# A change to a kernel

A Trainium2 kernel in raw Bass. Each change is traced through the code before it is run; then its result is given, and at the end why.

## The inputs

The reference program's inputs, by name, type and shape:

~~~text
L0_attn_x: float32 [16, 256, 128]
L0_attn_W_qkv: float32 [128, 384]
L0_attn_b_qkv: float32 [384]
L0_attn_W_out: float32 [128, 128]
L0_attn_b_out: float32 [128]
L0_ffn_ln1_g: float32 [128]
L0_ffn_ln1_b: float32 [128]
L0_ffn_attn_w: float32 [128, 128]
L0_ffn_ln2_g: float32 [128]
L0_ffn_ln2_b: float32 [128]
L0_ffn_gate_w: float32 [8, 128]
L0_ffn_gate_proj: float32 [8, 512, 128]
L0_ffn_up_proj: float32 [8, 512, 128]
L0_ffn_down_proj: float32 [8, 128, 512]
~~~

## The kernel

This version passes the check below. Parts that the changes do not touch are left out, as marked.

~~~python
import concourse.bass as bass
import concourse.mybir as mybir
from contextlib import ExitStack
import numpy as np
F32 = mybir.dt.float32
F32R = mybir.dt.float32r
BF16 = mybir.dt.bfloat16
I32 = mybir.dt.int32
U32 = mybir.dt.uint32
ALU = mybir.AluOpType
ACT = mybir.ActivationFunctionType
AX = mybir.AxisListType
B, S, D = 16, 256, 128
P = 128
NT = S // P
T = B * S
E, TOPK, INTER = 8, 2, 512
NC = INTER // P
EPS = 1e-5
# ... lines 20 to 45 stand in the diff
BQ, BK, BV, G1, B1, G2, B2 = range(256, 263)
NPAR_A = 263
WVT, WO, BOUT, AW, GW = 263, 391, 519, 647, 775
NPAR = 783
C_ID, C_TRI, C_ONE, C_IOTA8, C_BASE, C_SLOT, C_CUM = 0, 128, 256, 384, 392, 400, 424
NCON = C_CUM + E * E
def constants():
    c = np.zeros((P, NCON), np.float32)
    c[:, C_ID:C_ID + P] = np.eye(P)
    c[:, C_TRI:C_TRI + P] = np.triu(np.ones((P, P)), 1)
# ... lines 56 to 62 stand in the diff
    p = np.arange(P)[:, None, None]
    b, t = np.divmod(np.arange(TOKEN_TILES)[None, :, None], NT)
    d = ((b * P + p) * NT + t) * TOPK + np.arange(TOPK)[None, None, :]
    fill = Y_ROWS + np.arange(P)[:, None]
    return np.concatenate([d.reshape(P, -1), fill], axis=1).astype(np.int32)
NDST = TOKEN_TILES * TOPK + 1
RING = 4
# ... lines 70 to 75 stand in the diff
    w_v = weights.rearrange("p (j n) -> p j n", j=3)
    out_v = out.rearrange("b (p t) d -> b p (t d)", p=P)
    expert_rows = nc.dram_tensor("expert_rows", [X_ROWS, ROW], F32, kind="Internal").ap()
    moe_rows = nc.dram_tensor("moe_rows", [Y_ROWS, D], F32, kind="Internal").ap()
    moe_v = moe_rows.rearrange("(b p t k) d -> b p (t k d)", p=P, k=TOPK, t=NT)
    with ExitStack() as ctx:
        def sb(name, shape, dt=F32):
            return ctx.enter_context(nc.sbuf_tensor(name, shape, dt))
        def ring(name, shape, dt=F32, n=2):
            return [sb(f"{name}{i}", shape, dt) for i in range(n)]
        def sem(name):
            return ctx.enter_context(nc.semaphore(name))
        params = sb("params", [P, NPAR])
        const = sb("const", [P, NCON])
        dests = sb("dests", [P, NDST], I32)
# ... lines 91 to 94 left out
        bv_wide = sb("bv_wide", [P, P])
        b1_wide = sb("b1_wide", [P, P])
        b2_wide = sb("b2_wide", [P, P])
        minus_mean = sb("minus_mean", [P, P])
# ... lines 99 to 111 left out
        rows = sb("rows", [P, TOKEN_TILES, TOPK, ROW])
# ... lines 113 to 140 left out
        base = sb("base", [P, E])
# ... lines 142 to 147 left out
        cnt_i = sb("cnt_i", [1, E], I32)
        full_i = sb("full_i", [1, E], I32)
        cumm = sb("cumm", [1, E, E])
        cfull = sb("cfull", [1, E])
        cum = sb("cum", [1, E])
        named = sb("named", [1, E + 1])
        cnamed = sb("cnamed", [1, E])
        taken = sb("taken", [1, E + 1])
        step_e = sb("step_e", [1, E])
        done = sb("done", [1, LAST_SLOTS, E])
        donet = sb("donet", [1, LAST_SLOTS, E])
# ... lines 159 to 186 stand in the diff
        var3 = ring("var3", [P, GT])
        rs3 = ring("rs3", [P, GT])
        shift3 = ring("shift3", [P, GT])
        xs_flat = xs[:, :, :, :].rearrange("p b t d -> p (b t d)")
        xs_tile = lambda g: xs[:, g // NT, g % NT, :]
        banks = [ctx.enter_context(nc.psum_tensor(f"bank{i}", [P, 512], F32)) for i in range(8)]
        side = lambda b: 1 if b % 2 and b < 2 * FILL else 0
        in_qp, in_s, in_vo = [banks[1], banks[0]], [banks[3], banks[2]], [banks[5], banks[4]]
        in_nr = banks[7]
# ... lines 196 to 202 left out
        in_r = lambda g: (in_nr if g >= FILL - 2 else banks[6])[:, NT * A_COLS:]
# ... lines 204 to 206 left out
        in_a = lambda b: in_nr if b % 2 else banks[6] if b // 2 < FILL - 2 else banks[4] if b // 2 == FILL - 2 else banks[5]
        ps_a = lambda b: in_a(b)[:, 0:NT * A_COLS].rearrange("p (t c) -> p t c", t=NT)
        def tiles(g):
            return slice(GT * g, GT * g + GT)
        FREE = LAST_FROM
# ... lines 212 to 220 stand in the diff
                 "bsplit_zero bias_ready bq_ready wide_ready g1aw_done c_ps wa_done waT_ps waT_sb gate_ps wa_ready b2g_done "
                 "vo_ones dest_ready half_ready "
                 "k_ps q_sb v_ps v_sb s_ps max_done prob_done pT_ps pT_sb "
                 "o_ps rinv_done y_done st0_done mv0_done v0_done r0_done "
                 "sd0_done ratio_done lift_done shift0_done x1_done n1T_ps n1T_sb "
                 "a_ps h_done st2_done mv2_done v2_done r2_done c_shift_done "
                 "za_done zb_done zc_done lg_done "
# ... lines 228 to 240 stand in the diff
            return per * (i // n + 1)
        def at(q, r, first=0):
            g, left = divmod(q - r - CHUNKS // 2, CHUNKS)
            return g if left == 0 and first <= g < GROUPS else None
        def second(q, r):
            g = at(q, r)
            return g if g is not None and g >= FILL else None
# ... lines 248 to 254 stand in the diff
                lo, hi = X_LOADS[i]
                sp.dma_start(xs[:, lo:hi, :, :], x[:, lo:hi, :, :]).then_inc(x_in[i], 16)
            def load_xt(g):
                if g >= NXT:
                    sp.wait_ge(sm["v_ps"], 2 * (g - NXT) + 2)
                sp.dma_start(xT[g % NXT][:, :, :], xt[:, 2 * g:2 * g + 2, :]).then_inc(xt_in[g % NXT], 16)
            sp.dma_start(params[:, 0:NPAR_A], par[:, 0:NPAR_A]).then_inc(sm["para_in"], 16)
            def load_piece(i):
                if i >= NWR:
                    sp.wait_ge(sm["wlo_done" if i % 2 else "wlo2_done"], (i - NWR) // 2 + 1)
                sp.dma_start(w_raw[i % NWR], w_v[:, 0:2, i * WP:(i + 1) * WP]).then_inc(w_in[i % NWR], 16)
            load_xt(0)
            sp.dma_start(params[:, NPAR_A:NPAR], par[:, NPAR_A:NPAR]).then_inc(sm["par_in"], 16)
            sp.dma_start(const[:, :], con).then_inc(sm["con_in"], 16)
# ... lines 269 to 272 left out
            sp.dma_start(dests[:, :], dst).then_inc(sm["dst_in"], 16)
# ... lines 274 to 281 left out
            for i in range(12, B):
# ... lines 283 to 285 left out
            sp.wait_ge(sm["wlo_done"], B // 2)
            sp.wait_ge(sm["wlo2_done"], B // 2)
            for i in range(4):
# ... lines 289 to 298 stand in the diff
                if q == STEADY + 4:
                    load_x(4)
                for e in range(E):
# ... lines 302 to 324 stand in the diff
                if b >= YR:
                    sp.wait_ge(sm["z_done"], b - YR + 1)
                sp.dma_start(yin[b][:, :, :, :].rearrange("p t k d -> p (t k d)"), moe_v[b]
                             ).then_inc(y_in[b % YR], 16)
            for b in range(B):
                sp.wait_ge(sm["o_done"], NT * b + NT)
                sp.dma_start(out_v[b], xs[:, b, :, :].rearrange("p t d -> p (t d)")).then_inc(o_sent, 16)
            sp.wait_ge(o_sent, 16 * B)
        @block.tensor
        def _(pe):
            mm = nc.tensor.matmul
# ... lines 336 to 339 left out
            def qk(b):
                pe.wait_ge(xt_in[b // 2 % NXT], turn(b // 2, NXT))
                if b >= 2:
                    pe.wait_ge(sm["pT_sb"], b - 1 if b < 2 * FILL else b)
# ... lines 344 to 346 left out
                mm(ps_k(b), params[:, WK:WK + D], xt_of(b), start=True, stop=True).then_inc(sm["k_ps"], 1)
            def values(b):
# ... lines 349 to 353 left out
                if b >= 2:
                    pe.wait_ge(sm["y_done"], NT * (b - 1 if b < 2 * FILL else b))
                if b > 2 * FILL:
                    pe.wait_ge(sm["zb_done"], b - 2 if b % 2 else b - 3)
                mm(ps_v(b), ones[:, :], bias_split[:, :, :], start=True, stop=False)
                for t in range(NT):
                    last = mm(ps_v(b)[:, t, :], xt_of(b)[:, tok(t)], wvo[:, :], start=False, stop=(t == NT - 1))
                last.then_inc(sm["v_ps"], 1)
            def scores(b):
                pe.wait_ge(sm["q_sb"], 2 * b + 2)
                if b >= 2:
                    pe.wait_ge(sm["prob_done"], NT * (b - 1 if b < 2 * FILL else b))
                for t in range(NT):
                    last = mm(ps_s(b)[:, t * S:(t + 1) * S], qT[b % 2][:, tok(t)], kT[b % 2][:, :], start=True, stop=True)
                last.then_inc(sm["s_ps"], 1)
            def turn_prob(b):
                pe.wait_ge(sm["prob_done"], NT * b + NT)
                for kt in range(NT):
                    for t in range(NT):
                        last = nc.tensor.transpose(ps_p(b)[:, kt * S + t * P:kt * S + (t + 1) * P],
                                                   prob[b % 2][:, t, kt * P:(kt + 1) * P], ident)
                last.then_inc(sm["pT_ps"], 1)
            def context(b):
                pe.wait_ge(sm["pT_sb"], b + 1)
                pe.wait_ge(sm["v_sb"], b + 1)
                for t in range(NT):
                    for kt in range(NT):
                        last = mm(ps_o(b)[:, t, :], probT[b % 2][:, kt, tok(t)],
                                  vo[b % 2][:, kt, 0:D + 1], start=(kt == 0), stop=(kt == NT - 1))
                last.then_inc(sm["o_ps"], 1)
            def turn_n1(g):
                if g == 0:
                    pe.wait_ge(sm["wa_ready"], 1)
                elif g <= FILL - 2:
                    pe.wait_ge(sm["zb_done"], 2 * g)
                else:
                    pe.wait_ge(sm["base_done"], g)
                for j in range(GT):
                    pe.wait_ge(sm["x1_done"], GT * g + j + 1)
                    last = nc.tensor.transpose(ps_n[:, tok(j)], xs_tile(GT * g + j), ident)
                last.then_inc(sm["n1T_ps"], 1)
            def attn_w(b):
# ... lines 396 to 399 left out
                if b % 2 == 0 and g >= FILL - 2:
                    pe.wait_ge(sm["y_done"], NT * min(2 * max(g, FILL - 1) + (3 if g >= FILL - 1 else 2), B))
                for t in range(NT):
                    last = mm(ps_a(b)[:, t, :], nT[:, tok(b % 2 * NT + t)], wa[:, :], start=True, stop=True)
                last.then_inc(sm["a_ps"], 1)
            def rank(g):
# ... lines 406 to 408 left out
                pe.wait_ge(sm["zb_done"], 2 * g + 2)
                mm(ps_rt(g), tri[:, :], m[:, :, :], start=True, stop=False)
                for u in range(GT):
# ... lines 412 to 475 stand in the diff
                    pe.wait_ge(sm["tn_done"], i + 1)
                    if i == 0:
                        pe.wait_ge(sm["base_done"], FILL - 2)
                    else:
                        pe.wait_ge(sm["t32_done"], i)
                    nc.tensor.transpose(ps_x, tn[i % 2][:, :], ident).then_inc(sm["xr_ps"], 1)
# ... lines 482 to 629 left out
        def _(act):
            A = nc.scalar.activation
# ... lines 632 to 636 left out
            def query_key(b):
# ... lines 638 to 640 left out
                A(qT[b % 2][:, :], ps_q(b), ACT.Identity, bias=bq_s[:, :], scale=QSCALE).then_inc(sm["q_sb"], 1)
                A(kT[b % 2][:, :], ps_k(b), ACT.Identity, bias=col(BK)).then_inc(sm["q_sb"], 1)
            def values(b):
# ... lines 644 to 648 left out
                A(vo[b % 2][:, :, 0:D], ps_v(b), ACT.Copy).then_inc(sm["v_sb"], 1)
# ... lines 650 to 656 left out
            def prob_turned(b):
# ... lines 658 to 660 left out
                A(flat(probT[b % 2][:, :, :]), ps_p(b), ACT.Copy).then_inc(sm["pT_sb"], 1)
# ... lines 662 to 667 left out
            def n1_turned(g):
# ... lines 669 to 671 left out
                A(nT[:, :], ps_n, ACT.Copy).then_inc(sm["n1T_sb"], 1)
            def second_copy(g):
                act.wait_ge(sm["h_done"], tiles(g).stop)
                A(rows[:, tiles(g), 1, 0:D], rows[:, tiles(g), 0, 0:D], ACT.Copy).then_inc(sm["dup_done"], 1)
            def gap_exp(g):
                act.wait_ge(sm["gap_done"], g + 1)
                if g >= 2:
                    act.wait_ge(sm["wts_done"], 2 * (g - 1))
# ... lines 680 to 699 stand in the diff
                        act.wait_ge(sm["ga_done"], i - 1)
                    A(th[i % 2][:, :], ps_g(i)[:, :], ACT.Tanh, scale=0.5).then_inc(sm["th_done"], 1)
                i = tile(q, 0)
                if i is not None:
                    act.wait_ge(xr_in[i % RING], turn(i))
                    if i >= 2:
# ... lines 706 to 717 stand in the diff
                    gap_exp(g)
                g = at(q, 12, FILL - 1)
# ... lines 720 to 722 left out
                g = at(q, 13, FILL - 1)
                if g is not None:
                    n1_turned(g)
            def late(q):
                g = at(q, 0, FILL + 1)
# ... lines 728 to 750 left out
                if g is not None:
                    prob_turned(2 * g + 1)
# ... lines 753 to 759 stand in the diff
            query_key(1)
            cast(0)
# ... lines 762 to 764 left out
            A(wa_T[:, :], banks[6][:, 0:D], ACT.Copy).then_inc(sm["waT_sb"], 1)
# ... lines 766 to 850 left out
            for g in range(GROUPS):
                act.wait_ge(sm["shift3_done"], g + 1)
                act.wait_ge(sm["rs3_done"], g + 1)
                for j in range(GT):
                    b, t = 2 * g + j // NT, j % NT
                    A(xs[:, b, t, :], ps_z(b)[:, t, :], ACT.Identity,
                      bias=shift3[g % 2][:, j:j + 1], scale=rs3[g % 2][:, j:j + 1]).then_inc(sm["o_done"], 1)
        @block.vector
        def _(dve):
            V = nc.vector
            dve.wait_ge(sm["para_in"], 16)
            V.tensor_copy(bv_wide[:, :], params[:, BV:BV + 1].to_broadcast([P, P])).then_inc(sm["wide_ready"], 1)
            V.tensor_scalar(b1_wide[:, :], params[:, B1:B1 + 1].to_broadcast([P, P]), 1.0 / D, None, ALU.mult
                            ).then_inc(sm["wide_ready"], 1)
            V.tensor_copy(b2_wide[:, :], params[:, B2:B2 + 1].to_broadcast([P, P])).then_inc(sm["wide_ready"], 1)
            V.memset(minus_mean[:, :], -1.0 / D).then_inc(sm["wide_ready"], 1)
# ... lines 867 to 883 left out
            V.tensor_tensor(rest[0][:, :], bias[:, :], part_hi[:, :], ALU.subtract).then_inc(sm["bias_done"], 1)
# ... lines 885 to 892 left out
            V.tensor_tensor(rest[1][:, :], rest[0][:, :], part_mid[:, :], ALU.subtract).then_inc(sm["bias_done"], 1)
# ... lines 894 to 897 left out
            V.tensor_tensor(wa[:, 0:D], g1_aw[:, :], banks[4][:, 0:D], ALU.add).then_inc(sm["wa_done"], 1)
            V.tensor_tensor(wa[:, D:D + E], g2_gw[:, :], banks[4][:, D:D + E], ALU.add).then_inc(sm["wa_done"], 1)
            V.tensor_copy(b2_gate[:, :], banks[4][:, D + E:D + 2 * E]).then_inc(sm["b2g_done"], 1)
# ... lines 901 to 903 left out
            V.tensor_copy(base[:, :], const[:, C_BASE:C_BASE + E]).then_inc(sm["base_init"], 1)
            V.memset(named[:, :], 0.0).then_inc(sm["named_init"], 1)
            V.memset(cnamed[:, :], 0.0).then_inc(sm["named_init"], 1)
# ... lines 907 to 914 stand in the diff
                if b >= 2:
                    dve.wait_ge(sm["prob_done"], NT * (b - 1))
                V.tensor_reduce(negmax[b % 2][:, :], ps_s(b).rearrange("p (t k) -> p t k", t=NT), AX.X, ALU.max,
                                negate=True).then_inc(sm["max_done"], 1)
            def residual(b):
# ... lines 920 to 924 left out
                for t in range(NT):
                    V.scalar_tensor_tensor(xs[:, b, t, :], ps_o(b)[:, t, 0:D], rinv[b % 2][:, t:t + 1],
                                           xs[:, b, t, :], ALU.mult, ALU.add).then_inc(sm["y_done"], 1)
                for t in range(NT):
                    dve.wait_ge(sm["y_done"], NT * b + t + 1)
# ... lines 930 to 940 left out
            def x1_scale(g):
# ... lines 942 to 944 left out
                V.tensor_tensor(lift[:, :], sd0[:, 1, :], mv0[g % 2][:, :, 0], ALU.subtract).then_inc(sm["lift_done"], 1)
# ... lines 946 to 993 left out
            def choose(g):
# ... lines 995 to 999 left out
                V.tensor_tensor(gap[g % 2][:, :], top[:, :, 1], top[:, :, 0], ALU.subtract).then_inc(sm["gap_done"], 1)
# ... lines 1001 to 1010 left out
            def places(g):
# ... lines 1012 to 1021 left out
                V.tensor_tensor(base[:, :], ps_t(g), base[:, :], ALU.add).then_inc(sm["base_done"], 1)
                dve.wait_ge(sm["exp2_done"], g + 1)
                V.reciprocal(rows[:, tiles(g), 0, C_W], exp2[:, :]).then_inc(sm["wts_done"], 1)
# ... lines 1025 to 1027 left out
                                    ).then_inc(sm["place_done"], 1)
                dve.wait_ge(sm["wts_done"], 2 * g + 1)
                V.tensor_tensor(rows[:, tiles(g), 1, C_W], rows[:, tiles(g), 0, C_W], ex[g % 2][:, :], ALU.mult
# ... lines 1031 to 1046 stand in the diff
                                const[0:1, C_CUM:C_CUM + E * E].rearrange("p (a b) -> p a b", a=E), ALU.mult
                                ).then_inc(sm["plan_step"], 1)
                V.tensor_tensor(step_e[:, :], named[:, 1:E + 1], full_i[:, :], ALU.subtract).then_inc(sm["plan_step"], 1)
                dve.wait_ge(sm["plan_step"], at + 3)
                V.tensor_reduce(cfull[:, :], cumm[:, :, :], AX.X, ALU.add).then_inc(sm["plan_step"], 1)
                dve.wait_ge(sm["plan_step"], at + 5)
                V.tensor_tensor(cum[:, :], cfull[:, :], cnamed[:, :], ALU.subtract).then_inc(sm["plan_step"], 1)
                dve.wait_ge(sm["plan_step"], at + 6)
                V.tensor_tensor(done[:, 0:n, :], cum[:, :].unsqueeze(1).to_broadcast([1, n, E]),
                                const[0:1, C_SLOT:C_SLOT + n].unsqueeze(2).to_broadcast([1, n, E]),
                                ALU.is_le).then_inc(sm["plan_step"], 1)
                dve.wait_ge(sm["plan_step"], at + 7)
                V.scalar_tensor_tensor(donet[:, 0:n, :], step_e[:, :].unsqueeze(1).to_broadcast([1, n, E]), float(REGION),
                                       done[:, 0:n, :], ALU.add, ALU.mult).then_inc(sm["plan_step"], 1)
                V.tensor_reduce(eidx[:, 0:n], done[:, 0:n, :], AX.X, ALU.add).then_inc(sm["plan_step"], 1)
                dve.wait_ge(sm["plan_step"], at + 8)
                V.tensor_reduce(past[:, 0:n], donet[:, 0:n, :], AX.X, ALU.add).then_inc(sm["plan_step"], 1)
                dve.wait_ge(sm["plan_step"], at + 9)
                V.tensor_scalar(woff[:, first:first + n], eidx[:, 0:n], float(E - 1), float(INTER), ALU.min, ALU.mult
                                ).then_inc(sm["plan_done"], 1)
                dve.wait_ge(sm["plan_step"], at + 10)
                V.scalar_tensor_tensor(ereg[:, 0:n], past[:, 0:n], named[0:1, 0:1], const[0:1, C_SLOT:C_SLOT + n],
                                       ALU.add, ALU.add).then_inc(sm["plan_step"], 1)
                dve.wait_ge(sm["plan_step"], at + 11)
                V.tensor_scalar(rowoff[:, first:first + n], ereg[:, 0:n], float(PAD_ROW), None, ALU.min
# ... lines 1072 to 1100 stand in the diff
                    dve.wait_ge(sm["u_ps"], i + 1)
                    V.tensor_tensor(hid[i % 2][:, :], hid[i % 2][:, :], ps_u(i)[:, :], ALU.mult
                                    ).then_inc(sm["hid_done"], 1)
            def early(q):
# ... lines 1105 to 1108 left out
                g = at(q, 2, FILL + 1)
# ... lines 1110 to 1127 left out
            def late(q):
# ... lines 1129 to 1132 left out
                if g is not None:
                    choose(g)
                g = at(q, 19)
# ... lines 1136 to 1142 stand in the diff
            dve.wait_ge(sm["dst_in"], 16)
# ... lines 1144 to 1152 stand in the diff
            split(0)
            split(2)
            split(4)
# ... lines 1156 to 1187 left out
            variances(2)
            choose(1)
# ... lines 1190 to 1196 stand in the diff
            residual(8)
            hidden(4)
# ... lines 1199 to 1202 left out
            largest(10)
            variances(4)
            logits(2)
# ... lines 1206 to 1212 stand in the diff
                    early(q)
                    experts(q)
                late(q)
# ... lines 1216 to 1221 left out
            for b in range(B):
# ... lines 1223 to 1240 left out
            last_shift(GROUPS - 1)
        @block.gpsimd
        def _(pool):
            G = nc.gpsimd
            pool.wait_ge(sm["half_ready"], 1)
            last_row = pool.to_reg(Y_ROWS - 1)
            def send(g, i, k):
                G.indirect_dma_start(
                    out=expert_rows[:, :],
# ... lines 1250 to 1256 stand in the diff
                        out=moe_rows[:, :],
                        out_offset=bass.IndirectOffsetOnAxis(ap=xrow[i % XR][:, C_DST:C_DST + 1].bitcast(I32), axis=0),
                        in_=ysb[i % RING][:, :], in_offset=None, bounds_check=last_row, oob_is_err=False
                    ).then_inc(y_sent[i % RING], 16)
                i = tile(q, 0)
                if i is not None and i < 2 * TOKEN_TILES:
                    pool.wait_ge(sm["h_done"], i // 2 + 1)
                    pool.wait_ge(sm["n1T_ps"], i // (2 * GT) + 1)
                    at_cols = slice(i % 2 * RES, i % 2 * RES + RES)
                    G.tensor_tensor(xs_tile(i // 2)[:, at_cols], xs_tile(i // 2)[:, at_cols], rows[:, i // 2, 0, at_cols],
# ... lines 1267 to 1289 left out
            def second_root(g):
# ... lines 1291 to 1295 left out
                G.tensor_tensor(r2[g % 2][:, :], v2[g % 2][:, :], mhalf[:, 0:GT], ALU.pow
                                ).then_inc(sm["r2_done"], 1)
            def late(q):
# ... lines 1299 to 1302 left out
                g = at(q, 15)
                if g is not None:
# ... lines 1305 to 1312 stand in the diff
            split(5)
            split(7)
# ... lines 1315 to 1333 left out
            for g in range(GROUPS):
# ... lines 1335 to 1339 left out
                if g < GROUPS // 2:
                    b = 8 + 2 * g
                    pool.wait_ge(y_in[b % YR], turn(b, YR))
# ... lines 1343 to 1370 left out
~~~

## The check

Each version is built for the chip and then run in the instruction-level simulator with its race detector on. The run must end, and the outputs must be finite and agree with the reference within bounds. A version can fail by a data race, a semaphore race, a deadlock, NaN or inf, wrong values, a read of memory that it has not written, or a refusal by the build. The simulator fills memory that was never written with NaN and refuses most reads of bytes that still belong to an earlier tile. The race detector takes semaphore waits and drains, with what follows from them, as order. Queue order serves between TensorE's matmuls and transposes, except in the row-tile case below; on another engine it does not order a compute instruction's write after an earlier compute instruction's read, whatever the distance. It also counts as data races, when nothing orders them, two engines on one PSUM bank and 32-partition quadrant, reads included; two matmuls from different row tiles of one tiling mode into one bank and quadrant; and two Pool instructions in which different Q7 cores both read or both write the same 16 partitions, the cores being counted from each operand's start partition. A wait on an engine's compute instruction covers its earlier compute instructions. Most reads of SBUF or PSUM bytes last written under another tensor's name are refused, padding included.

## Change 1, to the kernel above

~~~diff
--- before.py
+++ after.py
@@ -20,26 +20,30 @@
 QSCALE = float(D) ** -0.5
 C_SHIFT, C_R, C_W, C_DST = D, D + 1, D + 2, D + 3
 ROW = D + 4
-REGION = T + P
+ROWS2 = 2 * P
+REGION = T + ROWS2
 PAD_ROW = E * REGION
-X_ROWS = PAD_ROW + P
+X_ROWS = PAD_ROW + ROWS2
 Y_ROWS = T * TOPK
-MOE_TILES = T * TOPK // P + E - 1
+PAIRS = T * TOPK // ROWS2 + E - 1
+MOE_TILES = 2 * PAIRS
 TOKEN_TILES = T // P
 RES = D // 2
 A_COLS = D + 2 * E
 GROUPS = B // 2
 GT = 2 * NT
 CHUNKS = 8
-SLOTS = 8
+SLOTS = 4
 LAST = GROUPS - 1
-LAST_FROM = SLOTS * (LAST - 1)
-LAST_SLOTS = MOE_TILES - LAST_FROM
+PLAN_FROM = 2
+LAST_PAIR = SLOTS * (LAST - PLAN_FROM)
+LAST_FROM = 2 * LAST_PAIR
+LAST_SLOTS = PAIRS - LAST_PAIR
 FILL = 5
 STEADY = CHUNKS * FILL
-TILE_FROM = STEADY
+TILE_FROM = STEADY + CHUNKS
 def plan_of(i):
-    return min(i // SLOTS + 1, LAST)
+    return min(i // (2 * SLOTS) + PLAN_FROM, LAST)
 X_LOADS = [(0, 2), (2, 4), (4, 8), (8, 12), (12, 16)]
 X_LOAD_OF = {b: i for i, (lo, hi) in enumerate(X_LOADS) for b in range(lo, hi)}
 WQ, WK = 0, 128
@@ -56,7 +60,7 @@
     c[:, C_ONE:C_ONE + P] = 1.0
     c[:, C_IOTA8:C_IOTA8 + E] = np.arange(E)
     c[:, C_BASE:C_BASE + E] = np.arange(E) * REGION
-    c[:, C_SLOT:C_SLOT + LAST_SLOTS] = np.arange(LAST_SLOTS) * P
+    c[:, C_SLOT:C_SLOT + LAST_SLOTS] = np.arange(LAST_SLOTS) * ROWS2
     c[:, C_CUM:C_CUM + E * E] = np.tril(np.ones((E, E))).reshape(-1)
     return c
 def destinations():
@@ -70,6 +74,7 @@
 YR = 8
 NWR = 12
 NWD = 8
+NWN = 4
 NXT = 3
 XR = 12
 def block_kernel(nc, x, xt, par, con, dst, weights, out):
@@ -159,28 +164,26 @@
         eidx = sb("eidx", [1, LAST_SLOTS])
         past = sb("past", [1, LAST_SLOTS])
         ereg = sb("ereg", [1, LAST_SLOTS])
-        woff = sb("woff", [1, MOE_TILES], I32)
-        rowoff = sb("rowoff", [1, MOE_TILES], I32)
+        woff = sb("woff", [1, PAIRS], I32)
+        rowoff = sb("rowoff", [1, PAIRS], I32)
         fill_at = sb("fill_at", [1, E], I32)
-        fill = sb("fill", [P, ROW])
+        fill = sb("fill", [P, 2, ROW])
         NW = E * INTER
         WP = NW // B
-        w_hi = sb("w_hi", [P, 2, NW], F32R)
-        w_lo = sb("w_lo", [P, 2, NW], F32R)
+        w_split = sb("w_split", [P, B, 2, 2, WP], F32R)
+        w_flat = w_split[:, :, :, :, :].rearrange("p i l j n -> p (i l j n)").bitcast(F32).rearrange("p (n f) -> p n f", f=4)
+        w_now = ring("w_now", [P, 2, 2, WP], F32R, n=NWN)
         wd = sb("wd", [P, NW])
-        w_raw = [wd[:, k * 2 * WP:(k + 1) * 2 * WP].rearrange("p (j n) -> p j n", j=2) for k in range(NWD)] + [
-            a[:, :, :] for a in ring("w_raw", [P, 2, WP], n=NWR - NWD)]
-        xrow = ring("xrow", [P, ROW], n=XR)
-        tn = ring("tn", [P, D])
-        t32 = ring("t32", [P, P])
-        t_hi = ring("t_hi", [P, P], F32R)
-        t_lo = ring("t_lo", [P, P], F32R)
         th = ring("th", [P, INTER])
         hid = ring("hid", [P, INTER])
-        hidT = ring("hidT", [P, INTER])
+        w_raw = [wd[:, k * 2 * WP:(k + 1) * 2 * WP].rearrange("p (j n) -> p j n", j=2) for k in range(NWD)] + [
+            a[:, :].rearrange("p (j n) -> p j n", j=2) for a in th + hid]
+        xrow = ring("xrow", [P, ROW], n=XR)
+        tn, t32 = [b2_wide, minus_mean], [bv_wide, b1_wide]
+        t_hi = ring("t_hi", [P, ROWS2], F32R)
+        t_lo = ring("t_lo", [P, ROWS2], F32R)
         ysb = ring("ysb", [P, D], n=RING)
-        YB = NT * TOPK * D
-        yin = [w_lo[:, b * YB // NW, b * YB % NW:b * YB % NW + YB].bitcast(F32).rearrange(
+        yin = [w_split[:, b, 1, :, :].rearrange("p j n -> p (j n)").bitcast(F32).rearrange(
             "p (t k d) -> p t k d", t=NT, k=TOPK) for b in range(B)]
         st3 = sb("st3", [P, GT, 6])
         mv3 = ring("mv3", [P, GT, 2])
@@ -212,9 +215,8 @@
         two = lambda i: 1 if i >= FREE and i % 2 else 0
         ps_g = lambda i: banks[two(i)]
         ps_u = lambda i: banks[2 + two(i)]
-        ps_h = lambda i: banks[4 + two(i)]
+        ps_y = lambda i: banks[4 + (1 if i >= FREE and i // 2 % 2 else 0)][:, 0:2 * D].rearrange("p (t d) -> p t d", t=2)
         ps_x = banks[6][:, 0:P]
-        ps_y = banks[6][:, P:2 * P]
         ps_z = lambda b: banks[b % 8][:, 0:NT * D].rearrange("p (t d) -> p t d", t=NT)
         ident = const[:, C_ID:C_ID + P]
         names = ("para_in par_in con_in dst_in wd_in cast_done wvo_ps wvo_copied biasv_ps bias_done "
@@ -228,13 +230,13 @@
                  "top_done topi_done onehot_done member_zero member_done gap_done ex_done exp2_done wts_done "
                  "t_ps slots_done picked_done place_done base_done base_init res_done named_init "
                  "plan_step ends_done plan_done fill_ready fill_done dup_done cr_done whi_done wlo_done wlo2_done "
-                 "tn_done xr_ps t32_done thi_done tlo_done g_ps u_ps th_done ga_done hid_done hT_ps hT_sb y_ps ysb_done "
+                 "tn_done xr_ps t32_done thi_done tlo_done g_ps u_ps th_done ga_done hid_done y_ps ysb_done "
                  "yadd_done z_done st3_done mv3_done var3_done rs3_done shift3_done o_done").split()
         sm = {n: sem(n) for n in names}
         def sems(name, n=2):
             return [sem(f"{name}{i}") for i in range(n)]
         xt_in, x_in = sems("xt_in", NXT), sems("x_in", len(X_LOADS))
-        w_in, sent = sems("w_in", NWR), sems("sent", GROUPS)
+        w_in, wn_in, sent = sems("w_in", NWR), sems("wn_in", NWN), sems("sent", GROUPS)
         xr_in, y_sent, y_in, o_sent = sems("xr_in", RING), sems("y_sent", RING), sems("y_in", YR), sem("o_sent")
         block = ctx.enter_context(nc.Block())
         def turn(i, n=RING, per=16):
@@ -248,7 +250,7 @@
         def tile(q, stage):
             i = q - TILE_FROM - stage
             return i if 0 <= i < MOE_TILES else None
-        ALL = TILE_FROM + MOE_TILES + 7
+        ALL = TILE_FROM + MOE_TILES + 8
         @block.sync
         def _(sp):
             def load_x(i):
@@ -289,10 +291,11 @@
                 cs = slice(i * NW // 4, (i + 1) * NW // 4)
                 sp.dma_start(wd[:, cs], w_v[:, 2, cs]).then_inc(sm["wd_in"], 16)
             sp.wait_ge(sm["fill_ready"], 3)
-            sp.dma_start(expert_rows[PAD_ROW:PAD_ROW + P, :], fill[:, :]).then_inc(sm["fill_done"], 16)
+            two_of = lambda rows: rows.rearrange("(p two) d -> p two d", two=2)
+            sp.dma_start(two_of(expert_rows[PAD_ROW:PAD_ROW + ROWS2, :]), fill[:, :, :]).then_inc(sm["fill_done"], 16)
             load_xt(5)
             FILL_FROM = CHUNKS * LAST + 25
-            for q in range(TILE_FROM - 2, ALL):
+            for q in range(STEADY - 3, ALL):
                 g = at(q, -7)
                 if g is not None:
                     load_xt(g)
@@ -302,23 +305,31 @@
                     if q == FILL_FROM + e // 2:
                         if e == 0:
                             sp.wait_ge(sm["ends_done"], 1)
-                        end = sp.value_load(fill_at[0:1, e:e + 1], min_val=0, max_val=X_ROWS - P)
-                        sp.dma_start(expert_rows[bass.ds(end, P), :], fill[:, :]).then_inc(sm["fill_done"], 16)
-                i = tile(q, -2)
+                        end = sp.value_load(fill_at[0:1, e:e + 1], min_val=0, max_val=X_ROWS - ROWS2)
+                        sp.dma_start(two_of(expert_rows[bass.ds(end, ROWS2), :]), fill[:, :, :]).then_inc(sm["fill_done"], 16)
+                i = tile(q, 1)
+                if i is not None:
+                    half = sp.value_load(woff[0:1, i // 2:i // 2 + 1], min_val=0, max_val=(E - 1) * INTER)
+                    if i >= NWN:
+                        sp.wait_ge(sm["u_ps"], i - NWN + 1)
+                    sp.dma_start(w_now[i % NWN][:, :, :, :].rearrange("p l j n -> p (l j n)").bitcast(F32),
+                                 w_flat[:, bass.ds(half + i % 2 * WP, WP), :].rearrange("p n f -> p (n f)")
+                                 ).then_inc(wn_in[i % NWN], 16)
+                i = tile(q, -3)
                 if i is not None:
                     k = plan_of(i)
-                    if i % SLOTS == 0 and i <= LAST_FROM:
-                        for g in range(k + 1) if k == 1 else (k,):
+                    if i % (2 * SLOTS) == 0 and i <= LAST_FROM:
+                        for g in range(k + 1) if k == PLAN_FROM else (k,):
                             sp.wait_ge(sent[g], 16 * GT * TOPK)
-                        sp.wait_ge(sm["plan_done"], 2 * k)
+                        sp.wait_ge(sm["plan_done"], 2 * (k - PLAN_FROM + 1))
                     if i == LAST_FROM:
                         sp.wait_ge(sm["fill_done"], 16 * (E + 1))
-                    at_row = sp.value_load(rowoff[0:1, i:i + 1], min_val=0, max_val=X_ROWS - P)
+                    at_row = sp.value_load(rowoff[0:1, i // 2:i // 2 + 1], min_val=0, max_val=X_ROWS - ROWS2)
                     if i >= RING:
                         sp.wait_ge(sm["tn_done"], i - RING + 1)
                     if i >= XR:
                         sp.wait_ge(y_sent[i % RING], turn(i - XR))
-                    sp.dma_start(xrow[i % XR][:, :], expert_rows[bass.ds(at_row, P), :]).then_inc(xr_in[i % RING], 16)
+                    sp.dma_start(xrow[i % XR][:, :], expert_rows[i % 2 * P:, :][bass.ds(at_row, P), :]).then_inc(xr_in[i % RING], 16)
             for r in range(RING):
                 sp.wait_ge(y_sent[r], 16 * len(range(r, MOE_TILES, RING)))
             for b in range(B):
@@ -412,64 +423,52 @@
                     last = mm(ps_rt(g)[:, u + 1:, :], ones[:, :], m[:, u:u + 1, :].to_broadcast([P, GT - u, E]),
                               start=False, stop=(u == GT - 1))
                 last.then_inc(sm["t_ps"], 1)
-            gate_reg = pe.alloc_register("gate_at")
             down_reg = pe.alloc_register("down_at")
             def at_weights(reg):
                 return pe.snap(reg).with_bounds(min_val=0, max_val=(E - 1) * INTER)
-            def gate_up(w, j, bank, i2):
-                mm(bank[:, :], t_hi[i2][:, :], w_hi[:, j, w], start=True, stop=False)
-                mm(bank[:, :], t_hi[i2][:, :], w_lo[:, j, w], start=False, stop=False)
-                return mm(bank[:, :], t_lo[i2][:, :], w_hi[:, j, w], start=False, stop=True)
+            def gate_up(j, bank, i):
+                w, hi, lo = w_now[i % NWN], t_hi[i // 2 % 2], t_lo[i // 2 % 2]
+                for c in range(2):
+                    to, cs = bank[:, c * ROWS2:(c + 1) * ROWS2], slice(c * P, (c + 1) * P)
+                    mm(to, w[:, 0, j, cs], hi[:, :], start=True, stop=False)
+                    mm(to, w[:, 1, j, cs], hi[:, :], start=False, stop=False)
+                    last = mm(to, w[:, 0, j, cs], lo[:, :], start=False, stop=True)
+                return last
             def experts(q):
-                i = tile(q, 3)
+                i = tile(q, 4)
                 if i is not None:
-                    w_gate = at_weights(gate_reg)
                     if i == 0:
-                        pe.wait_ge(sm["wlo_done"], B // 2)
-                        pe.wait_ge(sm["wlo2_done"], B // 2)
                         pe.wait_ge(sm["pT_sb"], 2 * FILL)
                         pe.wait_ge(sm["prob_done"], 2 * FILL * NT)
-                    pe.wait_ge(sm["tlo_done"], i + 1)
+                    if i % 2 == 0:
+                        pe.wait_ge(sm["tlo_done"], i + 2)
+                    pe.wait_ge(wn_in[i % NWN], turn(i, NWN))
                     two_ago = i - 2 if i >= FREE + 2 else i - 1
                     if two_ago >= 0:
                         pe.wait_ge(sm["ga_done"], two_ago + 1)
-                    gate_up(bass.ds(w_gate, INTER), 0, ps_g(i), i % 2).then_inc(sm["g_ps"], 1)
+                    gate_up(0, ps_g(i), i).then_inc(sm["g_ps"], 1)
                     if two_ago >= 0:
                         pe.wait_ge(sm["hid_done"], two_ago + 1)
-                    gate_up(bass.ds(w_gate, INTER), 1, ps_u(i), i % 2).then_inc(sm["u_ps"], 1)
-                i = tile(q, 2)
-                if i is not None:
-                    if i % SLOTS == 0 and i <= LAST_FROM:
-                        pe.wait_ge(sm["plan_done"], 2 * plan_of(i))
-                    pe.reg_load(gate_reg, woff[0:1, i:i + 1])
+                    gate_up(1, ps_u(i), i).then_inc(sm["u_ps"], 1)
                 i = tile(q, 5)
                 if i is not None:
-                    pe.reg_load(down_reg, woff[0:1, i:i + 1])
-                i = tile(q, 4)
-                if i is not None:
-                    pe.wait_ge(sm["hid_done"], i + 1)
-                    if i == 0:
-                        pe.wait_ge(sm["y_done"], 2 * FILL * NT)
-                        pe.wait_ge(sm["zb_done"], 2 * (FILL - 2) + 1)
-                    two_ago = i - 2 if i >= FREE + 2 else i - 1
-                    if two_ago >= 0:
-                        pe.wait_ge(sm["hT_sb"], two_ago + 1)
-                    for c in range(NC):
-                        last = nc.tensor.transpose(ps_h(i)[:, c * P:(c + 1) * P],
-                                                   hid[i % 2][:, c * P:(c + 1) * P], ident)
-                    last.then_inc(sm["hT_ps"], 1)
-                i = tile(q, 5)
-                if i is not None:
+                    if i % (2 * SLOTS) == 0 and i <= LAST_FROM:
+                        pe.wait_ge(sm["plan_done"], 2 * (plan_of(i) - PLAN_FROM + 1))
+                    if i % 2 == 0:
+                        pe.reg_load(down_reg, woff[0:1, i // 2:i // 2 + 1])
                     w = at_weights(down_reg)
                     if i == 0:
                         pe.wait_ge(sm["wd_in"], 64)
-                    pe.wait_ge(sm["hT_sb"], i + 1)
-                    if i >= 1:
-                        pe.wait_ge(sm["ysb_done"], i)
-                    pe.wait_ge(sm["t32_done"], min(i + 4, MOE_TILES))
-                    for c in range(NC):
-                        last = mm(ps_y, hidT[i % 2][:, c * P:(c + 1) * P],
-                                  wd[:, bass.ds(w + c * P, P)], start=(c == 0), stop=(c == NC - 1))
+                        pe.wait_ge(sm["y_done"], 2 * FILL * NT)
+                        pe.wait_ge(sm["zb_done"], 2 * (FILL - 2) + 1)
+                    pe.wait_ge(sm["hid_done"], i + 1)
+                    if i % 2 == 0 and i >= 2:
+                        pe.wait_ge(sm["ysb_done"], i - 2 if i >= FREE + 4 else i)
+                    for t in range(2):
+                        for c in range(2):
+                            last = mm(ps_y(i)[:, t, :], hid[i % 2][:, c * ROWS2 + t * P:c * ROWS2 + (t + 1) * P],
+                                      wd[:, bass.ds(w + (i % 2 * 2 + c) * P, P)],
+                                      start=(i % 2 == 0 and c == 0), stop=(i % 2 == 1 and c == 1))
                     last.then_inc(sm["y_ps"], 1)
                 i = tile(q, 1)
                 if i is not None:
@@ -680,20 +679,20 @@
                 A(ex[g % 2][:, :], gap[g % 2][:, :], ACT.Exp).then_inc(sm["ex_done"], 1)
             def experts(q):
                 i = tile(q, 6)
-                if i is not None:
+                if i is not None and i % 2:
                     act.wait_ge(sm["y_ps"], i + 1)
-                    act.wait_ge(sm["xr_ps"], min(i + 5, MOE_TILES))
-                    if i >= RING:
-                        act.wait_ge(y_sent[i % RING], turn(i) - 16)
-                    A(ysb[i % RING][:, :], ps_y, ACT.Copy, scale=xrow[i % XR][:, C_W:C_W + 1]
-                      ).then_inc(sm["ysb_done"], 1)
+                    for k in (i - 1, i):
+                        if k >= RING:
+                            act.wait_ge(y_sent[k % RING], turn(k) - 16)
+                        A(ysb[k % RING][:, :], ps_y(k)[:, k % 2, :], ACT.Copy, scale=xrow[k % XR][:, C_W:C_W + 1]
+                          ).then_inc(sm["ysb_done"], 1)
                 i = tile(q, 2)
                 if i is not None:
                     act.wait_ge(sm["xr_ps"], i + 1)
                     if i >= 2:
                         act.wait_ge(sm["tlo_done"], i - 1)
                     A(t32[i % 2][:, :], ps_x, ACT.Identity, bias=col(B2), scale=col(G2)).then_inc(sm["t32_done"], 1)
-                i = tile(q, 3)
+                i = tile(q, 4)
                 if i is not None:
                     act.wait_ge(sm["g_ps"], i + 1)
                     if i >= 2:
@@ -706,12 +705,6 @@
                         act.wait_ge(sm["xr_ps"], i - 1)
                     A(tn[i % 2][:, :], xrow[i % XR][:, 0:D], ACT.Identity, bias=xrow[i % XR][:, C_SHIFT:C_SHIFT + 1],
                       scale=xrow[i % XR][:, C_R:C_R + 1]).then_inc(sm["tn_done"], 1)
-                i = tile(q, 4)
-                if i is not None:
-                    act.wait_ge(sm["hT_ps"], i + 1)
-                    if i >= 2:
-                        act.wait_ge(sm["y_ps"], i - 1)
-                    A(hidT[i % 2][:, :], ps_h(i)[:, :], ACT.Copy).then_inc(sm["hT_sb"], 1)
             def early(q):
                 g = at(q, 18)
                 if g is not None:
@@ -753,7 +746,7 @@
                     values(2 * g + 1)
             def cast(i):
                 act.wait_ge(w_in[i % NWR], turn(i, NWR))
-                A(w_hi[:, :, i * WP:(i + 1) * WP], w_raw[i % NWR], ACT.Copy).then_inc(sm["whi_done"], 1)
+                A(w_split[:, i, 0, :, :], w_raw[i % NWR], ACT.Copy).then_inc(sm["whi_done"], 1)
             query_key(0)
             act.wait_ge(sm["wvo_ps"], 1)
             A(wvo[:, :], banks[6][:, 0:D], ACT.Copy).then_inc(sm["wvo_copied"], 1)
@@ -907,8 +900,7 @@
             V.memset(taken[:, :], 0.0).then_inc(sm["named_init"], 1)
             def split(i):
                 dve.wait_ge(sm["whi_done"], i + 1)
-                cs = slice(i * WP, (i + 1) * WP)
-                V.tensor_tensor(w_lo[:, :, cs], w_raw[i % NWR], w_hi[:, :, cs].bitcast(F32),
+                V.tensor_tensor(w_split[:, i, 1, :, :], w_raw[i % NWR], w_split[:, i, 0, :, :].bitcast(F32),
                                 ALU.subtract).then_inc(sm["wlo2_done"], 1)
             def largest(b):
                 dve.wait_ge(sm["s_ps"], b + 1)
@@ -1031,16 +1023,16 @@
                                 ).then_inc(sm["wts_done"], 1)
             PLAN = 13
             def plan_tiles(g):
-                at = PLAN * (g - 1)
+                at = PLAN * (g - PLAN_FROM)
                 last = g == LAST
-                n, first = (LAST_SLOTS, LAST_FROM) if last else (SLOTS, SLOTS * (g - 1))
+                n, first = (LAST_SLOTS, LAST_PAIR) if last else (SLOTS, SLOTS * (g - PLAN_FROM))
                 dve.wait_ge(sm["base_done"], g + 1)
                 if last:
                     V.tensor_copy(fill_at[:, :], base[0:1, :]).then_inc(sm["ends_done"], 1)
-                V.scalar_tensor_tensor(cnt_i[:, :], base[0:1, :], float(P - 1) if last else 0.0,
+                V.scalar_tensor_tensor(cnt_i[:, :], base[0:1, :], float(ROWS2 - 1) if last else 0.0,
                                        const[0:1, C_BASE:C_BASE + E], ALU.add, ALU.subtract).then_inc(sm["plan_step"], 1)
                 dve.wait_ge(sm["plan_step"], at + 1)
-                V.tensor_single_scalar(full_i[:, :], cnt_i[:, :], -P, op=ALU.bitwise_and).then_inc(sm["plan_step"], 1)
+                V.tensor_single_scalar(full_i[:, :], cnt_i[:, :], -ROWS2, op=ALU.bitwise_and).then_inc(sm["plan_step"], 1)
                 dve.wait_ge(sm["plan_step"], at + 2)
                 dve.wait_ge(sm["named_init"], 3)
                 V.tensor_tensor(cumm[:, :, :], full_i[:, :].unsqueeze(1).to_broadcast([1, E, E]),
@@ -1072,29 +1064,30 @@
                                 ).then_inc(sm["plan_done"], 1)
                 if last:
                     return
-                V.tensor_scalar(taken[:, 1:E + 1], cum[:, :], float(SLOTS * P), None, ALU.min).then_inc(sm["plan_step"], 1)
+                V.tensor_scalar(taken[:, 1:E + 1], cum[:, :], float(SLOTS * ROWS2), None, ALU.min).then_inc(sm["plan_step"], 1)
                 dve.wait_ge(sm["plan_step"], at + 12)
                 V.tensor_tensor(named[:, 0:E], named[:, 0:E], taken[:, 1:E + 1], ALU.add).then_inc(sm["named_init"], 1)
                 V.tensor_tensor(cnamed[:, :], cnamed[:, :], taken[:, 1:E + 1], ALU.add).then_inc(sm["plan_step"], 1)
-                dve.wait_ge(sm["named_init"], 2 * g + 2)
+                dve.wait_ge(sm["named_init"], 2 * (g - PLAN_FROM) + 4)
                 V.tensor_tensor(named[:, 0:E], named[:, 0:E], taken[:, 0:E], ALU.subtract).then_inc(sm["named_init"], 1)
-                dve.wait_ge(sm["named_init"], 2 * g + 3)
+                dve.wait_ge(sm["named_init"], 2 * (g - PLAN_FROM) + 5)
                 dve.wait_ge(sm["plan_step"], at + 13)
             def experts(q):
                 i = tile(q, 2)
                 if i is not None:
                     dve.wait_ge(sm["t32_done"], i + 1)
-                    if i >= 2:
-                        dve.wait_ge(sm["u_ps"], i - 1)
-                    V.tensor_copy(t_hi[i % 2][:, :], t32[i % 2][:, :]).then_inc(sm["thi_done"], 1)
+                    if i >= 4 and i % 2 == 0:
+                        dve.wait_ge(sm["u_ps"], i - 2)
+                    k, to = i // 2 % 2, slice(i % 2 * P, i % 2 * P + P)
+                    V.tensor_copy(t_hi[k][:, to], t32[i % 2][:, :]).then_inc(sm["thi_done"], 1)
                     dve.wait_ge(sm["thi_done"], i + 1)
-                    V.tensor_tensor(t_lo[i % 2][:, :], t32[i % 2][:, :], t_hi[i % 2][:, :].bitcast(F32), ALU.subtract
+                    V.tensor_tensor(t_lo[k][:, to], t32[i % 2][:, :], t_hi[k][:, to].bitcast(F32), ALU.subtract
                                     ).then_inc(sm["tlo_done"], 1)
-                i = tile(q, 3)
+                i = tile(q, 4)
                 if i is not None:
                     dve.wait_ge(sm["th_done"], i + 1)
                     if i >= 2:
-                        dve.wait_ge(sm["hT_ps"], i - 1)
+                        dve.wait_ge(sm["y_ps"], i - 1)
                     V.scalar_tensor_tensor(hid[i % 2][:, :], th[i % 2][:, :], 1.0, ps_g(i)[:, :],
                                            ALU.add, ALU.mult).then_inc(sm["ga_done"], 1)
                     dve.wait_ge(sm["ga_done"], i + 1)
@@ -1136,7 +1129,7 @@
                 if g is not None:
                     places(g)
                 g = at(q, 20)
-                if g is not None and g >= 1:
+                if g is not None and g >= PLAN_FROM:
                     plan_tiles(g)
             largest(0)
             largest(1)
@@ -1144,9 +1137,9 @@
             V.tensor_copy(rows[:, :, :, C_DST].bitcast(I32),
                           dests[:, 0:TOKEN_TILES * TOPK].rearrange("p (g k) -> p g k", k=TOPK)
                           ).then_inc(sm["dest_ready"], 1)
-            V.memset(fill[:, 0:ROW], 0.0).then_inc(sm["fill_ready"], 1)
+            V.memset(fill[:, :, :], 0.0).then_inc(sm["fill_ready"], 1)
             dve.wait_ge(sm["fill_ready"], 1)
-            V.tensor_copy(fill[:, C_DST:C_DST + 1].bitcast(I32), dests[:, NDST - 1:NDST]
+            V.tensor_copy(fill[:, :, C_DST].bitcast(I32), dests[:, NDST - 1:NDST].to_broadcast([P, 2])
                           ).then_inc(sm["fill_ready"], 2)
             dve.wait_ge(sm["gate_ps"], 1)
             V.tensor_copy(wa[:, D + E:D + 2 * E], banks[6][:, D:D + E]).then_inc(sm["wa_ready"], 1)
@@ -1190,7 +1183,6 @@
             largest(8)
             places(1)
             x1_scale(2)
-            plan_tiles(1)
             residual(7)
             largest(9)
             variances(3)
@@ -1206,7 +1198,7 @@
             choose(2)
             places(2)
             for q in range(STEADY, ALL):
-                if q < STEADY + 4:
+                if q < TILE_FROM + 4:
                     experts(q)
                     early(q)
                 else:
@@ -1250,7 +1242,7 @@
                     out_offset=bass.IndirectOffsetOnAxis(ap=place[:, i, k:k + 1], axis=0),
                     in_=rows[:, i, k, :], in_offset=None).then_inc(sent[g], 16)
             def experts(q):
-                i = tile(q, 6)
+                i = tile(q, 7)
                 if i is not None:
                     pool.wait_ge(sm["ysb_done"], i + 1)
                     G.indirect_dma_start(
@@ -1305,8 +1297,7 @@
                     second_root(g)
             def split(i):
                 pool.wait_ge(sm["whi_done"], i + 1)
-                cs = slice(i * WP, (i + 1) * WP)
-                G.tensor_tensor(w_lo[:, :, cs], w_raw[i % NWR], w_hi[:, :, cs].bitcast(F32),
+                G.tensor_tensor(w_split[:, i, 1, :, :], w_raw[i % NWR], w_split[:, i, 0, :, :].bitcast(F32),
                                 ALU.subtract).then_inc(sm["wlo_done"], 1)
             split(1)
             split(3)
~~~

### Trace

1. Hunks in order.
- Constants: `ROWS2` 256, `REGION` 4352, `PAIRS` 32+7 = 39, `MOE_TILES` 78, `SLOTS` 4, `LAST_PAIR` 20, `LAST_FROM` = `FREE` = 40, `LAST_SLOTS` 19, `STEADY` 40, `TILE_FROM` 48.
- `C_SLOT` steps by 256; `NWN` 4.
- Buffers: `w_split`/`w_flat`, ring `w_now`; `w_raw` over `th` and `hid`; `tn`/`t32` over the wide buffers; wider `t_hi`/`t_lo`; `yin` over `w_split`; `hidT` gone.
- PSUM: `ps_h` gone, `ps_y` in bank 4 or 5. Semaphores: `hT_*` gone, `wn_in` new.
- SP: two-row fill, loop from `STEADY - 3`, `w_now` loads, row loads at stage -3.
- PE: transposed gate/up, down projection accumulated over two tiles. ACT, DVE, Pool: stages 4, 6, 7; paired copies.
- DVE: plans from group 2, `plan_tiles(1)` gone, two-row `fill` memset.

2. Constants. 19 slots fit the 24 columns 400..423. Group g leaves 4(g+1) pairs' worth of rows, and partial pairs waste less than 8. Plan 2 has at least 5 full pairs and needs 4; plan 3 has at least 9 and needs 8. The last plan needs at most 32+7 = 39. Each count closes.

3. `w_flat`. One chunk holds 2·2·256 = 1024 elements, or 256 groups of four. Expert e, half h starts at (2e+h)·256 = `half + i % 2 * WP`; the maximum end is 3584+256+256 = 4096. SP reads after `wlo_done` and `wlo2_done` reach 8, and each split followed its `whi_done`. Slot reuse waits `u_ps` i-3, covering tile i-4. This closes.

4. Aliases. `w_raw[8..11]` serve pieces 8..11 only. The first `th` write follows `g_ps`, hence `wn_in[0]`, hence SP's two split waits. `yin` writes follow all `y_sent`, behind PE's last `wn_in` wait. The last reads of the wide buffers are left out.

5. SP loop. It was `range(TILE_FROM - 2, ALL)` = from 38; now it is `range(STEADY - 3, ALL)` = from 37. The first body lines are `g = at(q, -7)` and `load_xt(g)`. `at` computes `divmod(q - r - CHUNKS // 2, CHUNKS)`. Old trips: q=38 gives 41, no group; q=45 gives 48, g=6; q=53 gives g=7. New first trip: q=37 gives 37+7-4 = 40, so g=5, left=0, and 5 < 8. Is group 5 already loaded? The line `load_xt(5)` stands just before the loop, unchanged. Group 5 is therefore loaded twice.

6. What the two calls do. Each waits `v_ps` >= 2·(5-3)+2 = 6, then writes `xT[2]` and increments `xt_in[2]` by 16. Does anything separate them? Between them stand only `FILL_FROM`, `two_of` and the loop head; the second `v_ps` wait is already satisfied and says nothing of the first DMA. The Trainium skill's page on DMA states that two DMAs through one engine or queue are not ordered in their writes, and that only a completion-semaphore wait orders them. The same bytes of `xT[2]` are written by two unordered DMAs.

7. The reader is also affected. `qk(10)` waits `turn(5, 3)` = 32 on `xt_in[2]`. Group 2 gives 16, the two copies 32 more, 48 in all. PE's 32 can be met by a mix of both copies' increments, or by the first while the second still writes what PE reads. Data are identical, but the accesses remain unordered. The semaphore ambiguity is a companion of the same fault.

8. Expert pipeline, cycles. PE stage 4 of tile a (q=52+a) needs `tlo_done` a+2, from DVE at q=51+a for even a. `t_hi` reuse at even i needs `u_ps` i-2, PE at q=49+i, while DVE is at 50+i. Hid reuse needs `y_ps` i-1, PE at 51+i against DVE at 52+i. PE stage 5 at even a needs `ysb_done` a, ACT at q=53+a, fed by `y_ps` a from PE at 52+a. No cycle appears.

9. Plans. For k=2..7 SP waits 2..12 and each plan gives 2. `named_init` starts at 3, reaches 4, then 5 for plan 2, matching its waits. Plan 7 falls at q=80, its first row load at q=85 and fills at 81..84.

10. `ps_y` banks. Tile 0 waits `y_done` 20 and `zb_done` 7, covering old bank 4 readers. Tile 42 takes bank 5, and 44 returns to 4 with `ysb_done` 42. Placement closes.

11. `ps_y` accumulation. Even tile: (t0,c0) start, (t0,c1), (t1,c0) start, (t1,c1). Both t lie in one bank. The skill's PSUM page says a start clears the written-bits of the whole 2 KiB bank in the written quadrants. So t1's start clears t0's bits, and the odd tile's (t0,c0), with start=False, overwrites t0's partial sum. The first 256 of 512 hidden units are lost for every even tile: wrong values, likely seen only at the final comparison.

12. Fill. `two_of` maps 256 rows onto [128, 2, ROW]; the maximum start `X_ROWS - ROWS2` = `PAD_ROW` stays in bounds. `fill[:, :, C_DST]` receives two copies of the out-of-range index after the memset wait.

13. Ranking. Two faults hold on every schedule. The double `load_xt(5)` is met at the loop's first trip, before any expert tile, as two unordered writes to `xT[2]`; the ambiguous `xt_in[2]` wait accompanies it. Likely the lost partial sum would show only in the output. The forecast is a data race on `xT[2]`, with a semaphore race the near alternative and wrong values behind both.

Verdict before the run: it fails with a data race (chance of passing: 2 in 100).

### Result

The version failed with a data race.

~~~text
RaceCondition: Single-core race (core 0)
WRITE(xT2) without proper synchronization with prior op WRITE(xT2) that updates xt_in2 to 32, but this WRITE only waited on xt_in2 >= 16. Both are SDMA packets (numbered per (queue, engine) ring, over the whole run, in the order their producers registered them): prior is packets on HWDGE queue of SP (qSPDynamicHW) engines 0,1,2,3,4,5,6,7,8,9,10,11,12,13,14,15 (#34 on engine 0); current is packets on HWDGE queue of SP (qSPDynamicHW) engines 0,1,2,3,4,5,6,7,8,9,10,11,12,13,14,15 (#35 on engine 0): same ring (engine 0), but no packet from #34 up to (not including) #35 carries DMB or WB, and a bit [cut]
Prior Instruction I-96 :  SP DMACopy wait:S[v_ps]>=6 out=[dt.float32@xT2_set:[[512, 128], [1, 512]]] in=[dt.float32@xt_set+2560:[[4096, 128], [1, 512]]] queue=qSPDynamicHW mode=Copy oob_is_err=True cce_op=AluOpType.bypass single_packet=False ant_dge_precooked=True  update:S[xt_in2]+=16
Current Instruction I-98 :  SP DMACopy wait:S[v_ps]>=6 out=[dt.float32@xT2_set:[[512, 128], [1, 512]]] in=[dt.float32@xt_set+2560:[[4096, 128], [1, 512]]] queue=qSPDynamicHW mode=Copy oob_is_err=True cce_op=AluOpType.bypass single_packet=False ant_dge_precooked=True  update:S[xt_in2]+=16
~~~

## Trying a fix

Steps 5 and 6 found it: I-96 is `load_xt(5)`, I-98 its repeat at q=37; both wait only `v_ps` 6, and I-98 needs `xt_in2` 32. Starting at `STEADY - 2` drops the repeat. Step 11's second start in `ps_y` needs mending too.

~~~diff
--- before.py
+++ after.py
@@ -296,5 +296,5 @@
             load_xt(5)
             FILL_FROM = CHUNKS * LAST + 25
-            for q in range(STEADY - 3, ALL):
+            for q in range(STEADY - 2, ALL):
                 g = at(q, -7)
                 if g is not None:
@@ -469,5 +469,5 @@
                             last = mm(ps_y(i)[:, t, :], hid[i % 2][:, c * ROWS2 + t * P:c * ROWS2 + (t + 1) * P],
                                       wd[:, bass.ds(w + (i % 2 * 2 + c) * P, P)],
-                                      start=(i % 2 == 0 and c == 0), stop=(i % 2 == 1 and c == 1))
+                                      start=(i % 2 == 0 and t == 0 and c == 0), stop=(i % 2 == 1 and c == 1))
                     last.then_inc(sm["y_ps"], 1)
                 i = tile(q, 1)
~~~

The loop again starts at 38, so group 5 is loaded once and `xt_in[2]` ends at 32; groups 6 and 7 and `load_x(4)` keep their trips. One start per pair clears the bank, the t=1 half then overwrites on clear bits, and the odd tile adds to both halves. The main risk is a hidden race on the reused wide buffers or banks, whose last readers are partly left out. Chance of passing: 83 in 100.

The patched version stopped with an error in the simulator.

~~~text
RuntimeError: I-3515: start=False matmul into bank4 outside an open accumulation group in that PSUM bank (none started, already stopped, or the data belongs to another group): missing start=True?
~~~

### A second try, on top of the first

The run shows the race on `xT[2]` gone; the second line of the first try fell short. The message refuses a matmul with start=False into `bank4`; which matmul I-3515 is, it does not say. Two places of the patched chain may fit. In an even tile, t=0 alone starts, on columns 0 to 127, and t=1 then adds to columns 128 to 255 that no start wrote. In the odd tile, t=0 stops at c=1 and t=1 goes on after that stop. A repair can start once over both halves and stop once, as `values` and `rank` do. A first matmul of `ident` with the zeros in `fill[:, :, 0:D]` opens all 256 columns; the only stop moves to t=1, c=1 of the odd tile. Both `hid` uses keep their tiles.

~~~diff
--- before.py
+++ after.py
@@ -465,9 +465,11 @@
                     if i % 2 == 0 and i >= 2:
                         pe.wait_ge(sm["ysb_done"], i - 2 if i >= FREE + 4 else i)
+                    if i % 2 == 0:
+                        mm(ps_y(i), ident, fill[:, :, 0:D], start=True, stop=False)
                     for t in range(2):
                         for c in range(2):
                             last = mm(ps_y(i)[:, t, :], hid[i % 2][:, c * ROWS2 + t * P:c * ROWS2 + (t + 1) * P],
                                       wd[:, bass.ds(w + (i % 2 * 2 + c) * P, P)],
-                                      start=(i % 2 == 0 and t == 0 and c == 0), stop=(i % 2 == 1 and c == 1))
+                                      start=False, stop=(i % 2 == 1 and t == 1 and c == 1))
                     last.then_inc(sm["y_ps"], 1)
                 i = tile(q, 1)
~~~

Every pair now opens its bank over both halves with exact zeros, all eight products add, and one stop ends the group; gate, up and transpose matmuls between them use other banks. The `plan_done` wait at tile 0 covers the earlier `fill` memset by DVE, and the index column is not read. What remains is a fault behind this error, likely on a reused buffer whose last reader is left out. Chance of passing: 82 in 100.

The patched version passed the check.

The pass confirms both repairs together, in the simulator only, as the patched version was not run on a chip. It cures both faults and keeps the change; the price is an extra matmul per pair. The second try's "t=1 then adds to columns 128 to 255 that no start wrote" is false: t=0's start cleared the written-bits of the whole bank, so t=1 overwrites. By the rules of those bits the first try's chain already sums rightly on hardware, where the stop has no effect; the moved stop answers only the simulator.

## Why change 1 failed

Step 6 gives the rule that decides the race. Before the change the loop began at 38, where `at(38, -7)` forms 41, remainder 1, so `load_xt(5)` before the loop was the only load of group 5. The repair removes the duplicate.

The runs brought out a second matter, the accumulation in `ps_y`. The kernel before the change kept one output in one chain: start at c=0, stop at the last c. The change puts two outputs in one bank and holds both open over two tiles. For this the Trainium skill's PSUM page gives as a remedy: start on the first matmul in the bank only, since a later start clears the bits of the first output. The stop has no observable effect on hardware by that page, but the simulator closes the group at it. The first try left a stop at t=0 of the odd tile, ahead of t=1's matmuls; one stop at the very end keeps the group open.

On a chip the two writes carry identical bytes, so that pair alone spoils nothing. However, `qk(10)` waits for 32, which increments of both copies can fill while some partitions still hold group 2. The DMA page warns of stale partitions in this case. Whether the timing allows it is not run.

The trace in hindsight. The forecast was right, and steps 5 to 7 decided it.

Step 6 has one false statement: "Between them stand only `FILL_FROM`, `two_of` and the loop head". `two_of` is defined before the fill DMA, which precedes `load_xt(5)`. Between the calls stand `FILL_FROM`, the loop head, `g = at(q, -7)` and its test. The conclusion is untouched.

Step 11's second fault, the start of t=1 clearing the bits of t=0, recounts correctly. No run had it without the race, so its wrong values were not seen. Its "seen only at the final comparison", like step 13's "would show only in the output", is not settled: the first try showed that the simulator also refuses a matmul outside an open group.

Steps 4, 8 and 10 lean partly on left-out lines; the patched version's pass settles those doubts for the simulator only.

To carry over. When a change moves the start of a pipelined loop, evaluate every stage test in it at each added trip, and compare the result with the loads already issued by hand before the loop. When two accumulation groups are open at once in one PSUM bank and quadrant, let no start come after the first of their matmuls and, for the simulator, no stop before the last. Groups that end one after the other, as in `attn_w`, may each have their own start.
